# A change to a kernel

A Trainium2 kernel in raw Bass. Each change is traced through the code before it is run; then its result is given, and at the end why.

## The inputs

From the reference program:

~~~python
kernel_name = 'mk_recurrent_d2_jaxref_r8_7eb036'
~~~

The reference program's inputs, by name, type and shape:

~~~text
L0_attn_x: float32 [32, 256, 128]
L0_attn_Wq: float32 [128, 128]
L0_attn_Wk: float32 [128, 128]
L0_attn_Wv: float32 [128, 128]
L0_attn_Wo: float32 [128, 128]
L0_ffn_centroids: float32 [8, 128]
L0_ffn_ln_g: float32 [8, 128]
L0_ffn_ln_b: float32 [8, 128]
L0_ffn_W1: float32 [8, 128, 512]
L0_ffn_b1: float32 [8, 512]
L0_ffn_W2: float32 [8, 512, 128]
L0_ffn_b2: float32 [8, 128]
L1_attn_w_r: float32 [128, 128]
L1_attn_w_k: float32 [128, 128]
L1_attn_w_v: float32 [128, 128]
L1_attn_w_g: float32 [128, 128]
L1_attn_w_o: float32 [128, 128]
L1_attn_time_maa_k: float32 [128]
L1_attn_time_maa_v: float32 [128]
L1_attn_time_maa_r: float32 [128]
L1_attn_time_maa_g: float32 [128]
L1_attn_time_decay: float32 [16]
L1_attn_time_faaaa: float32 [16]
L1_attn_ln_g: float32 [128]
L1_attn_ln_b: float32 [128]
L1_ffn_gate_w: float32 [128, 8]
L1_ffn_gate_b: float32 [8]
L1_ffn_w1: float32 [8, 128, 512]
L1_ffn_b1: float32 [8, 512]
L1_ffn_w2: float32 [8, 512, 128]
L1_ffn_b2: float32 [8, 128]
~~~

## The kernel

This version passes the check below. Parts that the changes do not touch are left out, as marked.

~~~python
from collections import namedtuple
from contextlib import ExitStack
import concourse.bass as bass
from concourse import mybir
ALU = mybir.AluOpType
ACT = mybir.ActivationFunctionType
F32 = mybir.dt.float32
I32 = mybir.dt.int32
U32 = mybir.dt.uint32
AX = mybir.AxisListType
P = 128
B, L, D = 32, 256, 128
TOK = B * L
NT = TOK // P
GT = 4
G = NT // GT
GW = GT * P
E, F = 8, 512
FC = F // P
HEADS, HN = 16, 8
SLOT = 256
HALVES = SLOT // P
CHOICES = (1, 2)
TILES = tuple(TOK * c // SLOT + E - 1 for c in CHOICES)
MAXT = max(TILES)
THR = TOK // SLOT
ROW = D + 2
NO_TOKEN = 2 * TOK
FILL = 16
FILLS = tuple(-(-t * SLOT // (P * FILL)) for t in TILES)
YB = 4
# ... lines 32 to 37 stand in the diff
HUGE = 3.0e38
ENGINES = 5
WB = 4
COL_PARAMS = 16 * 11
PARAMS = 16 * 12
LOADS_BEFORE = ((0,) * WB, tuple((TILES[0] + WB - 1 - q) // WB for q in range(WB)))
CREDIT = 2
WORDS = 11012
C_B1 = (0, E * FC)
C_LNG = 2 * E * FC
C_LNB = C_LNG + E
C_CENT = C_LNB + E
C_MAA = C_CENT + E
C_GNG = C_MAA + 4
C_GNB = C_GNG + 1
class Steps:
# ... lines 54 to 63 left out
def program(nc, a, out):
    with ExitStack() as ctx:
# ... lines 66 to 69 left out
        X = sb("X", [P, NT, D])
        XN = sb("XN", [P, NT, D])
        S = sb("S", [P, NT, D])
        XN2 = sb("XN2", [P, NT, D])
        KV = [XN2[:, par * NT // 2:(par + 1) * NT // 2, :].rearrange("p a b -> p (a b)") for par in range(2)]
# ... lines 75 to 82 left out
        IE8 = sb("IE8", [P, E])
        ITHR = sb("ITHR", [P, THR])
        ITILE = sb("ITILE", [P, MAXT])
        TAG = sb("TAG", [P, NT, 2])
# ... lines 87 to 95 left out
        MX = sb("MX", [P, 2, NT])
        IDX = sb("IDX", [P, NT])
# ... lines 98 to 100 left out
        POSF = sb("POSF", [P, NT])
        POS = sb("POS", [P, 2, NT], U32)
        WTS = sb("WTS", [P, 3, NT])
# ... lines 104 to 148 left out
        LNS = [some(la, "ln_steps var_made sd_made rs_made xn_made xn_kept xn_turned xt_made logits_made lg_kept")
# ... lines 150 to 157 left out
        got = [sem(f"got{q}") for q in range(YB)]
        FF = [some(la, "turned xf_made h_made "
                       "hid_made y_made dst_steps b2_made par_made y_kept y_out0 y_out1") for la in range(2)]
        CB = [some(la, "u_steps u_made silu_made post_steps x_made") for la in range(2)]
# ... lines 162 to 166 left out
        def rounds(eng, first, count, body, ways=2, turns=1):
            with eng.Fori(0, count // (ways * turns)) as it:
                for u in range(ways * turns):
                    q = (first + u) % ways
                    body(it * (ways * turns) + (first + u), q, it * turns + (first + u) // ways)
        def tile_rounds(eng, first, end, body):
            start = first
# ... lines 174 to 176 left out
            rounds(eng, start, end - start, body, WB)
        def hold(eng, s, value):
            eng.wait_ge(s, value)
            eng.sem_inc(passed, 1)
# ... lines 181 to 185 left out
        def grp(arr, g):
            return arr[:, bass.ds(g * GT, GT), :]
# ... lines 188 to 197 left out
        t2 = carve(S[:].rearrange("p a d -> p (a d)"), NT * D // 2 - 512)
        LG = t2(NT, E)
        RA, RB, RC, RD = [t2(NT, E) for _ in range(4)]
        RTH = t2(E, THR)
        RTT = t2(MAXT, E)
        RONE = t2(NT)
        OH = [t2(NT, E) for _ in range(2)]
# ... lines 205 to 221 left out
        F_D = [t4(HALVES, ROW) for _ in range(WB)]
# ... lines 223 to 229 left out
        M_Y = [t7(PT, D) for _ in range(2)]
        M_W = [t7(PT, D) for _ in range(2)]
        M_N = [t7(PT, D) for _ in range(2)]
        M_T = [t7(PT, P) for _ in range(2)]
        M_ST = [t7(PT, 6) for _ in range(2)]
        M_SM = [t7(8, PT) for _ in range(2)]
        t5 = carve()
        C_Y = [t5(2 * GT, D) for _ in range(YB)]
        C_U = [t5(GT, D) for _ in range(2)]
        C_S = [t5(GT, D) for _ in range(2)]
        C_T = [t5(GT, D) for _ in range(2)]
# ... lines 241 to 258 left out
        def load_b2(sp, la):
            src = a[f"L{la}_ffn_b2"].rearrange("(o e) d -> o (e d)", o=1).to_broadcast([P, E * D])
            sp.dma_start(B2[:].rearrange("p e d -> p (e d)"), src).then_inc(b2_in, 16)
        def sp_attention_loads(sp, la, dst, sems, turned, src, ahead):
            sc = SC[la]
            n = 16 * GT * CHOICES[la]
            def load(i, par, use):
                hold(sp, turned, i + 1)
                sp.dma_start(dst[par], grp(XN, i)).then_inc(sems[par], 16)
            def stage(g, par, use, first=False):
                if not first:
                    hold(sp, (sc.sent0, sc.sent1)[par], n * use)
                sp.dma_start(STAGE[par][:, :, 0:D], grp(src, g)).then_inc((sc.staged0, sc.staged1)[par], 16)
# ... lines 272 to 279 left out
            rounds(sp, 2, G - 2 - ahead, both)
            for g in range(G - ahead, G):
                stage(g, g % 2, g // 2)
        def sp_experts(sp, la):
# ... lines 284 to 286 left out
            def load(t, q, use, first=False):
                e = sp.value_load(TE[0:1, bass.ds(t, 1)], min_val=0, max_val=E - 1)
                if not first:
# ... lines 290 to 292 left out
                if not first:
# ... lines 294 to 296 left out
                if not first:
# ... lines 298 to 303 left out
        def pool_send(pool, la, ahead):
            c, s = CHOICES[la], SC[la]
            sent = (s.sent0, s.sent1)
            def send(g, par, use, first=False):
# ... lines 308 to 311 left out
                if not first:
                    hold(pool, sent[par], use * 16 * GT * c)
                pool.tensor_copy(POS_ST[par][:, 0:c, :], POS[:, 0:c, bass.ds(g * GT, GT)]).then_inc(s.slots_staged, 1)
                pool.tensor_copy(STAGE[par][:, :, D:ROW], grp(TAG, g)).then_inc(s.slots_staged, 1)
# ... lines 316 to 326 left out
            rounds(pool, 2, G - 4, send)
# ... lines 328 to 331 left out
        def pool_store_y(pool, la):
            f = FF[la]
            def store(t, q, use):
                hold(pool, f.y_kept, t + CREDIT + 1)
                for h in range(HALVES):
                    pool.indirect_dma_start(
                        out=ybuf, out_offset=bass.IndirectOffsetOnAxis(ap=DST[:, q, h:h + 1], axis=0),
                        in_=F_Y[q % 2][:, h, :], in_offset=None).then_inc((f.y_out0, f.y_out1)[q % 2], 16)
            tile_rounds(pool, 0, TILES[la], store)
            pool.wait_ge(f.y_out0, 16 * HALVES * ((TILES[la] + 1) // 2))
            pool.wait_ge(f.y_out1, 16 * HALVES * (TILES[la] // 2))
        def weight(i, g):
            return WTS[:, i, bass.ds(g * GT, GT)].unsqueeze(2).to_broadcast([P, GT, D])
        def pool_combine(pool):
            def second_choice(g, q, use):
# ... lines 347 to 356 stand in the diff
                    hold(sp, CB[1].u_made, g - YB + 1)
                for i in range(CHOICES[1]):
                    rows = ybuf[i * TOK:(i + 1) * TOK, :].rearrange("(n p) d -> p n d", p=P)
                    sp.dma_start(C_Y[q][:, i * GT:(i + 1) * GT, :], rows[:, bass.ds(g * GT, GT), :]
                                 ).then_inc(got[q], 16)
            def store(g):
                hold(sp, CB[1].x_made, g + CREDIT + 1)
# ... lines 364 to 374 stand in the diff
            rows = ybuf[0:TOK, :].rearrange("(n p) d -> p n d", p=P)
            def fetch(i, par, use, first=False):
                if not first:
                    hold(sp, CB[0].silu_made, i - 1)
                sp.dma_start(M_Y[par], rows[:, bass.ds(i * PT, PT), :]).then_inc(got[par], 16)
            for i in range(2):
                fetch(i, i, 0, True)
            rounds(sp, 2, PAIRS - 2, fetch)
        def pair(arr, i):
            return arr[:, bass.ds(i * PT, PT), :]
        def pool_norm(pool):
            s = LNS[0]
            def apply(i, par, use):
                hold(pool, s.rs_made, i + 1)
                hold(pool, s.xn_kept, i + 1)
# ... lines 390 to 392 left out
                of_rows = lambda k: SM[par][:, k, DVE_TILES:GT].unsqueeze(2).to_broadcast([P, n, D])
                x = X[:, bass.ds((use + par * (G // 2)) * GT + DVE_TILES, n), :]
                pool.tensor_tensor(out, x, of_rows(0), ALU.subtract).then_inc(xp_made, 1)
                hold(pool, xp_made, 2 * i + 1)
                pool.tensor_tensor(out, out, of_rows(7), ALU.mult).then_inc(xp_made, 1)
            rounds(pool, 0, G, apply, turns=2)
        def pool_merge(pool):
            def add(i, par, use):
                hold(pool, got[par], 16 * (use + 1))
                pool.tensor_tensor(M_Y[par], M_Y[par], pair(XN, i), ALU.add).then_inc(CB[0].u_made, 1)
            def result(i, par):
                hold(pool, CB[0].post_steps, i + 1)
                pool.tensor_tensor(pair(X, i), pair(X, i), M_W[par], ALU.add).then_inc(CB[0].x_made, 1)
            def body(i, par, use):
                result(i - 1, 1 - par)
                add(i + 2, par, use + 1)
            add(0, 0, 0)
            add(1, 1, 0)
            add(2, 0, 1)
            body(1, 1, 0)
            rounds(pool, 2, PAIRS - 4, body)
            for i in range(PAIRS - 3, PAIRS):
                result(i, i % 2)
        def pe_norm(pe, la):
            s = LNS[la]
            router = GWT[:] if la else COLS[:, C_CENT:C_CENT + E]
            norm, turned, n = (M_N, M_T, PT) if la else (XN_ST, XT_ST, GT)
            steps, banks = NT // n, n // GT
# ... lines 421 to 431 left out
            def logits(i, par):
                pe.wait_ge(s.xt_made, i + CREDIT + 1)
                pe.wait_ge(s.lg_kept, i + 1)
# ... lines 435 to 438 left out
            def body(i, par, use):
                turn(i, par)
                logits(i - 1, 1 - par)
            turn(0, 0)
            rounds(pe, 1, steps - 2, body)
            body(steps - 1, 1, steps // 2 - 1)
            logits(steps - 1, 1)
        def pe_ranks(pe, la):
            r = RT[la]
            pe.wait_ge(r.onehot_made, 1)
            oh = RA.rearrange("p t e -> p (t e)")
# ... lines 450 to 452 left out
        def pe_linear_attention(pe):
# ... lines 454 to 499 left out
            def body(g, par, use, first=False, left=2):
                if left > 0:
                    project(g + 1, 1 - par)
                sums(g, par)
                if not first:
                    turn_back(g - 1)
                if left > 1:
                    turn(g + 2, par, use + 1)
                apply(g, par)
                if not first:
                    final(g - 1)
# ... lines 511 to 514 left out
            body(0, 0, 0, first=True)
            body(1, 1, 0)
            rounds(pe, 2, G - 4, body, turns=2)
# ... lines 518 to 521 left out
        def pe_experts(pe, la):
# ... lines 523 to 543 left out
            def result(t, q, use):
                par = q % 2
                pe.wait_ge(f.hid_made, t + CREDIT + 1)
                pe.wait_ge(f.y_kept, t + 1)
                for h in range(HALVES):
                    for c in range(FC):
                        last = pe.matmul(PS[:, 6 + par, h * D:(h + 1) * D], F_H[par][:, c, h * P:(h + 1) * P],
                                         F_W2[q][:, c, :], start=(c == 0), stop=(c == FC - 1))
                last.then_inc(f.y_made, 1)
            def body(t, q, use):
                turn(t + 1, (q + 1) % WB, use + (q + 1) // WB)
                hidden(t, q, use)
                result(t - 1, (q - 1) % WB, use + (q - 1) // WB)
# ... lines 557 to 561 left out
            for t in (n - 2, n - 1):
                result(t, t % WB, t // WB)
        def pe_recurrence(pe):
# ... lines 565 to 574 left out
            def project_kvr(g, first=False):
                pe.wait_ge(RW.mixed, g + 1)
                pe.wait_ge(RW.r_kept, g)
                if not first:
# ... lines 579 to 615 left out
            def body(g, par, use, has=(1, 1, 1, 1)):
                chunk(g, par, 0)
                chunk(g, par, 1)
                if has[2] and has[1]:
                    project_kvr(g + 1, not has[0])
                chunk(g, par, 2)
                if has[0]:
                    final(g - 2)
                if has[3]:
                    turn(g + 2, par, use + 1)
                chunk(g, par, 3)
                if has[2]:
                    project_g(g + 1)
                if has[1]:
                    turn_back(g - 1)
# ... lines 631 to 640 left out
        def all_groups(eng, body):
            body(0, 0, 0, (0, 0, 1, 1))
            body(1, 1, 0, (0, 1, 1, 1))
            rounds(eng, 2, G - 4, body, turns=2)
            body(G - 2, (G - 2) % 2, (G - 2) // 2, (1, 1, 1, 0))
            body(G - 1, (G - 1) % 2, (G - 1) // 2, (1, 1, 0, 0))
        def act_norm(act):
# ... lines 648 to 653 left out
            def keep(i, par, use):
                hold(act, s.xn_made, i + 1)
                hold(act, xp_made, 2 * i + 2)
                nc.scalar.activation(grp(XN, use + par * (G // 2)), XN_ST[par], ACT.Copy).then_inc(s.xn_kept, 1)
# ... lines 658 to 668 left out
            def body(i, par, use):
                root(i, par, BOTH_COLS)
                second(i - 1, 1 - par, use + par - 1)
                keep(i - 1, 1 - par, use + par - 1)
# ... lines 673 to 679 left out
            rounds(act, 3, G - 4, body, turns=2)
# ... lines 681 to 687 left out
        def act_merge(act):
            b, s = CB[0], LNS[1]
            act.sem_inc(b.x_made, CREDIT)
            act.sem_inc(s.xn_kept, CREDIT)
            act.sem_inc(s.xt_made, CREDIT)
            def silu(i, par):
                act.wait_ge(b.u_made, i + 1)
                act.wait_ge(b.x_made, i + 1)
# ... lines 696 to 706 left out
            def body(i, par, use):
                silu(i + 1, 1 - par)
                keep(i - 3, 1 - par)
                root(i - 1, 1 - par)
# ... lines 711 to 715 left out
            rounds(act, 3, PAIRS - 4, body)
# ... lines 717 to 722 left out
        def act_linear_attention(act):
# ... lines 724 to 737 left out
            def keep_s(g):
                hold(act, AT.s_made, g + CREDIT + 1)
                nc.scalar.activation(grp(S, g), PS[:, 7, :].rearrange("p (a d) -> p a d", d=D), ACT.Copy
                                     ).then_inc(AT.s_kept, 1)
            def body(g, par, use, first=False, left=2):
                if left > 0:
                    exps(g + 1, 1 - par)
                if not first:
                    keep_out(g - 1)
                if left > 1:
                    keep_turned(g + 2, par)
                if not first:
                    keep_s(g - 1)
# ... lines 751 to 756 left out
            body(0, 0, 0, first=True)
            body(1, 1, 0)
            rounds(act, 2, G - 4, body, turns=2)
# ... lines 760 to 766 left out
            def body(t, q, use):
                par = q % 2
                act.wait_ge(f.h_made, t + CREDIT + 1)
                act.wait_ge(f.par_made, t + 1)
                act.wait_ge(f.y_made, t + 1)
                for c in range(FC):
                    last = nc.scalar.activation(
                        F_H[par][:, c, :], PS[:, 2 + 2 * par + c // 2, (c % 2) * SLOT:(c % 2 + 1) * SLOT],
                        func, bias=F_PAR[par][:, c:c + 1])
                last.then_inc(f.hid_made, 1)
            tile_rounds(act, 0, TILES[la], body)
        def act_combine(act):
            b = CB[1]
            def body(g, par, use):
                act.wait_ge(b.u_made, g + 1)
                act.wait_ge(b.x_made, g + 1)
                nc.scalar.activation(C_S[par], C_U[par], ACT.Silu).then_inc(b.silu_made, 1)
            rounds(act, 0, G, body)
        def act_recurrence(act):
# ... lines 786 to 798 left out
            def gates(g, par, first=False):
                act.wait_ge(RW.g_made, g + 1)
                if not first:
# ... lines 802 to 814 left out
            def keep_s(g):
                hold(act, RW.s_made, g + 1)
                nc.scalar.activation(grp(S, g), PS[:, 2, :].rearrange("p (a d) -> p a d", d=D), ACT.Copy
                                     ).then_inc(RW.s_kept, 1)
            def body(g, par, use, has=(1, 1, 1, 1)):
                if has[2]:
                    keep_kvr(g + 1, 1 - par)
                if has[1]:
                    squares(g - 1)
                    roots(g - 1)
                if has[0]:
                    keep_s(g - 2)
                if has[3]:
                    keep_turned(g + 2, par)
                if has[1]:
                    affine(g - 1)
                if has[2]:
                    gates(g + 1, 1 - par, not has[1])
# ... lines 833 to 845 left out
        def variance_stages(v, s, k, st, sm):
            def sums():
                v.wait_ge(s.ln_steps, k.all())
                v.tensor_tensor(sm[:, 0, :], st[:, :, 1], st[:, :, 4], ALU.add).then_inc(s.ln_steps, k.one())
                v.tensor_tensor(sm[:, 1, :], st[:, :, 1], st[:, :, 4], ALU.subtract)
                v.tensor_tensor(sm[:, 2, :], st[:, :, 2], st[:, :, 5], ALU.add).then_inc(s.ln_steps, k.one())
            def squares():
                v.wait_ge(s.ln_steps, k.all())
                v.scalar_tensor_tensor(out=sm[:, 3, :], in0=sm[:, 1, :], scalar=D / 4.0, in1=sm[:, 1, :],
                                       op0=ALU.mult, op1=ALU.mult).then_inc(s.ln_steps, k.one())
                v.tensor_scalar(sm[:, 0, :], sm[:, 0, :], 0.5, None, ALU.mult).then_inc(s.ln_steps, k.one())
            def both():
                v.wait_ge(s.ln_steps, k.all())
                v.tensor_tensor(sm[:, 4, :], sm[:, 2, :], sm[:, 3, :], ALU.add).then_inc(s.ln_steps, k.one())
            def variance():
                v.wait_ge(s.ln_steps, k.all())
                v.tensor_scalar(sm[:, 5, :], sm[:, 4, :], 1.0 / D, LN_EPS, ALU.mult, ALU.add
                                ).then_inc(s.var_made, 1)
            return sums, squares, both, variance
        def dve_norm(v):
            s = LNS[0]
            k = Steps(s.ln_steps, 6)
            v.sem_inc(s.lg_kept, CREDIT)
            def moments(i, par, use, cols):
# ... lines 870 to 873 left out
                if cols.start == 0:
                    v.wait_ge(x_in[par], 16 * (use + 1))
                    for j in range(GT):
                        last = v.bn_stats(ST[par][:, j, :], row(X, use + par * (G // 2), j))
# ... lines 878 to 886 left out
            def second_bias(i, par):
                hold(v, s.rs_made, i + 1)
                v.scalar_tensor_tensor(out=SM[par][:, 4, N_COLS], in0=SM[par][:, 0, N_COLS], scalar=-1.0,
                                       in1=SM[par][:, 7, N_COLS], op0=ALU.mult, op1=ALU.mult
                                       ).then_inc(nb_made, 1)
            def apply(i, par, use, j):
# ... lines 893 to 896 left out
                ins = v.tensor_scalar(XN_ST[par][:, j, :], row(X, use + par * (G // 2), j),
                                      SM[par][:, 0, j:j + 1], SM[par][:, 7, j:j + 1], ALU.subtract, ALU.mult)
                if j == DVE_TILES - 1:
                    ins.then_inc(s.xn_made, 1)
            def step(of_stats=None, of_norm=None):
                stages = (None,) * GT
                if of_stats:
                    i, par, use, cols = of_stats
                    moments(i, par, use, cols)
                    stages = variance_stages(v, s, k, ST[par][:, cols, :], SM[par][:, :, cols])
                if of_norm:
                    i, par, use, cols = of_norm
                    inverses(i, par, cols)
                for j in range(GT):
                    if stages[j]:
                        stages[j]()
                    if of_norm and j == 0 and cols.stop == 2 * GT:
                        second_bias(i, par)
                    if of_norm and cols.start == 0 and j < DVE_TILES:
                        apply(i, par, use, j)
            def logits(i, par, use):
                hold(v, s.logits_made, i + CREDIT + 1)
                v.tensor_copy(grp(LG, use + par * (G // 2)),
                              PS[:, 4 + par, 0:GT * E].rearrange("p (t e) -> p t e", e=E)).then_inc(s.lg_kept, 1)
            def body(i, par, use):
                step((i, par, use, BOTH_COLS), (i - 1, 1 - par, use + par - 1, BOTH_COLS))
                logits(i - 3, 1 - par, use + par - 2)
            half = G // 2
            step((0, 0, 0, X_COLS))
            step((1, 1, 0, X_COLS), (0, 0, 0, X_COLS))
            step((2, 0, 1, BOTH_COLS), (1, 1, 0, X_COLS))
            rounds(v, 3, G - 4, body, turns=2)
            body(G - 1, 1, half - 1)
            step((G, 0, half, N_COLS), (G - 1, 1, half - 1, BOTH_COLS))
            step((G + 1, 1, half, N_COLS), (G, 0, half, N_COLS))
# ... lines 932 to 938 stand in the diff
            def gated(i, par):
                hold(v, b.silu_made, i + 1)
                v.tensor_tensor(M_W[par], M_W[par], pair(S, i), ALU.mult).then_inc(b.post_steps, 1)
            def moments(i, par):
                k.at(i)
                if not (isinstance(i, int) and i < 2):
                    hold(v, s.xn_made, i - 1)
                hold(v, b.x_made, i + CREDIT + 1)
                for j in range(PT):
                    last = v.bn_stats(M_ST[par][:, j, :], row(X, 2 * i, j))
                last.then_inc(s.ln_steps, k.one())
            def inverses(i, par):
                v.wait_ge(s.sd_made, i + 1)
                v.reciprocal(M_SM[par][:, 7, :], M_SM[par][:, 6, :]).then_inc(s.rs_made, 1)
            def apply(i, par, j):
# ... lines 954 to 957 left out
                ins = v.tensor_scalar(M_N[par][:, j, :], row(X, 2 * i, j), M_SM[par][:, 0, j:j + 1],
                                      M_SM[par][:, 7, j:j + 1], ALU.subtract, ALU.mult)
                if j == PT - 1:
                    ins.then_inc(s.xn_made, 1)
            def logits(i, par):
                hold(v, s.logits_made, i + CREDIT + 1)
                v.tensor_tensor(pair(LG, i), PS[:, 4 + par, 0:PT * E].rearrange("p (t e) -> p t e", e=E),
                                GB[:].unsqueeze(1).to_broadcast([P, PT, E]), ALU.add).then_inc(s.lg_kept, 1)
            def body(i, par, use, has=(1, 1, 1, 1)):
                other = 1 - par
                stages = (None,) * 4
                if has[0]:
                    gated(i, par)
                if has[1]:
                    moments(i - 1, other)
                    stages = variance_stages(v, s, k, M_ST[other], M_SM[other])
                if has[2]:
                    inverses(i - 2, par)
                for j in range(4):
                    if stages[j]:
                        stages[j]()
                    if has[2]:
                        apply(i - 2, par, 2 * j)
                        apply(i - 2, par, 2 * j + 1)
                if has[3]:
                    logits(i - 4, par)
            body(0, 0, 0, (1, 0, 0, 0))
            body(1, 1, 0, (1, 1, 0, 0))
            body(2, 0, 1, (1, 1, 1, 0))
            body(3, 1, 1, (1, 1, 1, 0))
# ... lines 988 to 993 stand in the diff
            c, r = CHOICES[la], RT[la]
            k = Steps(r.rt_steps)
# ... lines 996 to 1016 stand in the diff
                    v.tensor_tensor(RA, OH[0], OH[1], ALU.add).then_inc(r.onehot_made, 1)
                    v.tensor_tensor(WTS[:, 2, :], MX[:, 1, :], MX[:, 0, :], ALU.subtract).then_inc(r.w_exp, 1)
                step(v.memset(RONE, 1.0))
            def weights():
                v.wait_ge(r.w_exp, 2)
                step(v.tensor_scalar(WTS[:, 0, :], WTS[:, 2, :], 1.0, None, ALU.add))
                step(v.reciprocal(WTS[:, 0, :], WTS[:, 0, :]))
                step(v.tensor_tensor(WTS[:, 1, :], WTS[:, 2, :], WTS[:, 0, :], ALU.mult))
            def keep_ranks():
                v.wait_ge(r.ranks_made, 1)
                v.tensor_copy(RD.rearrange("p t e -> p (t e)"), PS[:, 4, :])
                ins = v.tensor_copy(RB.rearrange("p t e -> p (t e)"), PS[:, 5, :])
                ins.then_inc(ranks_kept, 1)
                v.wait_ge(ranks_kept, la + 1)
            def running_totals():
                for e in range(E):
                    last = v.tensor_tensor_scan(RC[:, :, e], RONE, RB[:, :, e], 0.0, ALU.mult, ALU.add)
                step(last)
            def begins():
                step(v.tensor_copy(CNT[:, 0, :], RC[:, NT - 1, :]))
                step(v.tensor_tensor(RTH, CNT[:, 0, :].unsqueeze(2).to_broadcast([P, E, THR]),
                                     ITHR[:].unsqueeze(1).to_broadcast([P, E, THR]), ALU.is_gt))
                step(v.tensor_reduce(CNT[:, 1, :], RTH, AX.X, ALU.add))
                step(v.tensor_tensor_scan(CNT[:, 2, :], RONE[:, 0:E], CNT[:, 1, :], 0.0, ALU.mult, ALU.add))
                step(v.tensor_tensor(CNT[:, 3, :], CNT[:, 2, :], CNT[:, 1, :], ALU.subtract))
                step(v.tensor_scalar(CNT[:, 3, :], CNT[:, 3, :], float(SLOT), None, ALU.mult))
            def slots():
                step(v.tensor_tensor(RC, RC, RB, ALU.subtract))
                step(v.tensor_tensor(RC, RD, RC, ALU.add))
                step(v.tensor_tensor(RC, RC, CNT[:, 3, :].unsqueeze(1).to_broadcast([P, NT, E]), ALU.add))
                for i in range(c):
                    step(v.tensor_tensor(RD, RC, OH[i], ALU.mult))
                    step(v.tensor_reduce(POSF[:], RD, AX.X, ALU.add))
                    if i + 1 < c:
                        step(v.tensor_copy(POS[:, i, :], POSF[:]))
                    else:
                        v.tensor_copy(POS[:, i, :], POSF[:]).then_inc(slots_made, 1)
            def tiles():
                step(v.tensor_tensor(RTT, ITILE[:].unsqueeze(2).to_broadcast([P, MAXT, E]),
                                     CNT[:, 2, :].unsqueeze(1).to_broadcast([P, MAXT, E]), ALU.is_ge))
# ... lines 1057 to 1069 stand in the diff
                v.wait_ge(AT.ek_made, g + 1)
                v.tensor_scalar(A_E, A_E, 1.0, None, ALU.min).then_inc(AT.phi_steps, kp.one())
                v.wait_ge(AT.eq_made, g + 1)
                v.tensor_scalar(A_E2, A_E2, 1.0, None, ALU.min).then_inc(AT.phi_steps, kp.one())
                v.wait_ge(AT.phi_steps, kp.all() - 1)
                v.scalar_tensor_tensor(out=A_KF[par], in0=kv[:, :, 0, :], scalar=0.0, in1=A_E,
                                       op0=ALU.max, op1=ALU.add)
                v.wait_ge(AT.phi_steps, kp.all())
                v.scalar_tensor_tensor(out=A_QF[par], in0=PS[:, 1, :], scalar=0.0,
                                       in1=A_E2.rearrange("p a b -> p (a b)"), op0=ALU.max, op1=ALU.add
                                       ).then_inc(AT.phi_made, 1)
            def mask(g):
                v.wait_ge(AT.aug_made, g + 1)
                v.tensor_tensor(A_M, PS[:, 4, :].rearrange("p (s c) -> p s c", s=2)[:, :, 0:D + HEADS],
                                BLOCK[:].unsqueeze(1).to_broadcast([P, 2, D + HEADS]), ALU.mult
                                ).then_inc(AT.masked, 1)
            def divide(g):
                ko.at(g)
                v.wait_ge(AT.num_made, g + 1)
                v.tensor_scalar(A_DD, A_DEN, DEN_EPS, None, ALU.add).then_inc(AT.out_steps, ko.one())
# ... lines 1090 to 1092 left out
                v.tensor_tensor(A_O.rearrange("p t (h m) -> p t h m", m=HN),
                                A_NUM.rearrange("p t (h m) -> p t h m", m=HN),
                                A_DD.unsqueeze(3).to_broadcast([P, GT, HEADS, HN]), ALU.mult
                                ).then_inc(AT.out_made, 1)
            def body(g, par, use, final_group=False):
                mask(g)
                if not final_group:
                    phi(g + 1, 1 - par)
                divide(g)
            phi(0, 0)
            keep_ranks()
            body(0, 0, 0)
            running_totals()
            body(1, 1, 0)
            begins()
            body(2, 0, 1)
            slots()
            body(3, 1, 1)
            tiles()
            v.wait_ge(toep_cut, HEADS)
            for g in (4, 5):
                body(g, g % 2, g // 2)
                for h in range((g - 4) * HEADS // 2, (g - 3) * HEADS // 2):
                    v.scalar_tensor_tensor(out=TOEP[:, h, 0:P], in0=IDENT[:], scalar=TU[:, h:h + 1],
                                           in1=TOEP[:, h, 0:P], op0=ALU.mult, op1=ALU.add)
            rounds(v, 6, G - 8, body, turns=2)
            body(G - 2, 0, G // 2 - 1)
            body(G - 1, 1, G // 2 - 1, final_group=True)
        def dve_experts(v, la):
# ... lines 1122 to 1125 left out
            def destinations(t, q, use):
# ... lines 1127 to 1130 left out
                number, first = F_D[q][:, :, D], F_D[q][:, :, D + 1]
# ... lines 1132 to 1135 left out
                v.tensor_tensor(c, first, TEF[:, bass.ds(t, 1)].to_broadcast([P, HALVES]), ALU.not_equal
                                ).then_inc(f.dst_steps, kd.one())
                v.wait_ge(f.dst_steps, kd.all())
                v.scalar_tensor_tensor(out=c, in0=c, scalar=float(TOK), in1=number, op0=ALU.mult, op1=ALU.add
# ... lines 1140 to 1142 left out
            def inputs(t, q, use):
# ... lines 1144 to 1156 left out
                if la == 0:
                    v.tensor_scalar(F_X[par], ps, F_PAR[par][:, FC:FC + 1], F_PAR[par][:, FC + 1:FC + 2],
                                    ALU.mult, ALU.add).then_inc(f.xf_made, 1)
# ... lines 1160 to 1168 left out
            def result(t, q, use):
                par = q % 2
                v.wait_ge(f.y_made, t + CREDIT + 1)
                v.wait_ge(f.b2_made, t + 1)
                v.wait_ge(f.dst_steps, kd.per * (t + 1))
                if not (isinstance(t, int) and t < 2):
                    v.wait_ge((f.y_out0, f.y_out1)[par], 16 * HALVES * (2 * use + q // 2))
                ps = PS[:, 6 + par, 0:SLOT].rearrange("p (h d) -> p h d", d=D)
                v.tensor_tensor(F_Y[par], ps, F_B2[par].unsqueeze(1).to_broadcast([P, HALVES, D]), ALU.add
                                ).then_inc(f.y_kept, 1)
            def body(t, q, use):
                e = inputs(t + 1, (q + 1) % WB, use + (q + 1) // WB)
                result(t - 1, (q - 1) % WB, use + (q - 1) // WB)
                out_bias(e, t + 1, (q + 1) % 2)
# ... lines 1183 to 1185 left out
            for t in (n - 2, n - 1):
                result(t, t % WB, t // WB)
        def dve_combine(v):
            b = CB[1]
            ku = Steps(b.u_steps, 1)
            v.sem_inc(b.x_made, CREDIT)
            def first_choice(g, q, use):
                ku.at(g)
                v.wait_ge(got[q], GOT_BEFORE[q] + 16 * CHOICES[1] * (use + 1))
                if not (isinstance(g, int) and g < 2):
                    hold(v, b.silu_made, g - 1)
                v.tensor_tensor(C_U[q % 2], C_Y[q][:, 0:GT, :], weight(0, g), ALU.mult
                                ).then_inc(b.u_steps, ku.one())
            def total(g, q):
                v.wait_ge(b.u_steps, ku.all())
                v.wait_ge(w1_made, g + 1)
                v.tensor_tensor(C_U[q % 2], C_U[q % 2], C_Y[q][:, GT:2 * GT, :], ALU.add).then_inc(b.u_made, 1)
            def gated(g, par):
                hold(v, b.silu_made, g + 1)
# ... lines 1205 to 1213 stand in the diff
                if not first:
# ... lines 1215 to 1229 stand in the diff
            last.then_inc(RW.pad_zeroed, 1)
            v.wait_ge(RW.pad_zeroed, 1)
            v.sem_inc(RW.prod_made, CREDIT)
            def differences(g, par):
                v.wait_ge(RW.xt_made, g + 1)
                v.wait_ge(RW.mixed, g)
                v.tensor_tensor(R_XX.rearrange("p (s t) -> p s t", s=2), R_XT[par][:, :, 0:L],
                                R_XT[par][:, :, 1:L + 1], ALU.subtract).then_inc(RW.mix_steps, 1)
            def mixes(g, par):
                v.wait_ge(RW.g_made, g)
                v.wait_ge(RW.mix_steps, g + 1)
                for i in range(4):
                    last = v.scalar_tensor_tensor(out=R_MIX[:, i, :].rearrange("p (s t) -> p s t", s=2),
                                                  in0=R_XX.rearrange("p (s t) -> p s t", s=2),
                                                  scalar=COLS[:, C_MAA + i:C_MAA + i + 1],
                                                  in1=R_XT[par][:, :, 1:L + 1], op0=ALU.mult, op1=ALU.add)
                last.then_inc(RW.mixed, 1)
            def products(g, par, c):
# ... lines 1248 to 1255 left out
                v.tensor_tensor(prod, ps, r.unsqueeze(3).to_broadcast([P, HEADS, HN, HN]), ALU.mult
                                ).then_inc(RW.prod_made, 1)
            def total(g, par, c):
                v.wait_ge(RW.prod_made, 4 * g + c + 1 + CREDIT)
                v.tensor_reduce(R_Y[par][:, c * P:(c + 1) * P].rearrange("p (a m) -> p a m", m=HN),
                                R_P[c % 2].rearrange("p (a n m) -> p a m n", n=HN, m=HN), AX.X, ALU.add
                                ).then_inc(RW.red_made, 1)
            def means(g, par):
                kc.at(g)
                v.wait_ge(RW.red_made, 4 * g + 4)
                v.tensor_reduce(R_SM[:, 0, :], R_Y[par].rearrange("p (a m) -> p a m", m=HN), AX.X, ALU.add
                                ).then_inc(RW.gn_steps, kc.one())
            def center(g, par):
                v.wait_ge(RW.gn_steps, kc.all())
                v.wait_ge(RW.yg_made, g)
                v.scalar_tensor_tensor(out=R_YC.rearrange("p (a m) -> p a m", m=HN),
                                       in0=R_SM[:, 0, :].unsqueeze(2).to_broadcast([P, 64, HN]),
                                       scalar=-1.0 / HN, in1=R_Y[par].rearrange("p (a m) -> p a m", m=HN),
                                       op0=ALU.mult, op1=ALU.add).then_inc(RW.sq_in, 1)
            def sum_squares(g):
                v.wait_ge(RW.sq_made, g + 1)
                v.tensor_reduce(R_SM[:, 1, :], R_SQ.rearrange("p (a m) -> p a m", m=HN), AX.X, ALU.add
# ... lines 1278 to 1281 left out
            def normalize(g):
                v.wait_ge(RW.gn_steps, kc.all())
                v.tensor_tensor(R_YN.rearrange("p t (h m) -> p h t m", m=HN),
                                R_YC.rearrange("p (h t m) -> p h t m", t=GT, m=HN),
                                R_SM[:, 3, :].rearrange("p (h t) -> p h t", t=GT).unsqueeze(3)
                                .to_broadcast([P, HEADS, GT, HN]), ALU.mult).then_inc(RW.yn_made, 1)
            def gate(g, par):
# ... lines 1289 to 1291 left out
                v.tensor_tensor(R_YG, R_YA, R_G[par], ALU.mult).then_inc(RW.yg_made, 1)
            def body(g, par, use, has=(1, 1, 1, 1)):
                before, other = has[1], 1 - par
                if has[2] and before:
                    mixes(g + 1, other)
                if before:
                    means(g - 1, other)
                products(g, par, 0)
                if before:
                    center(g - 1, other)
                total(g, par, 0)
                products(g, par, 1)
                if before:
                    sum_squares(g - 1)
                total(g, par, 1)
                products(g, par, 2)
                if before:
                    inverses(g - 1)
                total(g, par, 2)
                if before:
                    normalize(g - 1)
                products(g, par, 3)
                total(g, par, 3)
                if before:
# ... lines 1316 to 1326 stand in the diff
            running_totals()
            begins()
            slots()
            tiles()
            all_groups(v, body)
            means(G - 1, (G - 1) % 2)
            center(G - 1, (G - 1) % 2)
            sum_squares(G - 1)
            inverses(G - 1)
            normalize(G - 1)
            gate(G - 1, (G - 1) % 2)
        block = ctx.enter_context(nc.Block())
        @block.sync
        def _(sp):
            row = lambda n: a[n].rearrange("(o d) -> o d", o=1)
            sp.dma_start(TD[:], row("L1_attn_time_decay").to_broadcast([P, HEADS])).then_inc(td_in, 16)
            for par in range(2):
                g = par * (G // 2)
                sp.dma_start(grp(X, g), x_dram[:, g * GT:(g + 1) * GT, :]).then_inc(x_in[par], 16)
# ... lines 1346 to 1353 left out
            def load_x(i, par, use):
                sp.wait_ge(x_in[par], 16 * use)
                g = use + par * (G // 2)
                sp.dma_start(grp(X, g), x_dram[:, bass.ds(g * GT, GT), :]).then_inc(x_in[par], 16)
            rounds(sp, 2, G - 2, load_x)
# ... lines 1359 to 1363 left out
            sp.dma_start(GB[:], row("L1_ffn_gate_b").to_broadcast([P, E])).then_inc(params_in, 16)
            sp.dma_start(TU[:], row("L1_attn_time_faaaa").to_broadcast([P, HEADS])).then_inc(params_in, 16)
# ... lines 1366 to 1386 left out
        def _(pool):
# ... lines 1388 to 1392 left out
            made(pool.affine_select(out=IDENT[:], in_=ONES[:], compare_op=ALU.is_equal, fill=0.0, base=0,
# ... lines 1394 to 1406 left out
            made(pool.iota(IE8[:], [[1, E]], base=-E, channel_multiplier=0, allow_small_or_imprecise_dtypes=True))
# ... lines 1408 to 1415 left out
            made(pool.iota(TAG[:, :, 0], [[P, NT]], base=0, channel_multiplier=1,
# ... lines 1417 to 1436 left out
            def kv_products(g, par):
# ... lines 1438 to 1440 left out
                pool.tensor_tensor(
                    KV[par].rearrange("p (a n m) -> p a n m", n=HN, m=HN),
                    R_K.rearrange("p (a n) -> p a n", n=HN).unsqueeze(3).to_broadcast([P, 64, HN, HN]),
                    R_V.rearrange("p (a m) -> p a m", m=HN).unsqueeze(2).to_broadcast([P, 64, HN, HN]),
                    ALU.mult).then_inc(RW.kv_made, 1)
# ... lines 1446 to 1487 left out
            barrier(act, 4)
            act_recurrence(act)
            barrier(act, 5)
            act_experts(act, 1, ACT.Gelu)
            barrier(act, 6)
            act_combine(act)
        @block.vector
        def _(v):
            v.memset(ROWS, 0.0).then_inc(rows_zeroed, 1)
            v.memset(EMPTY, 0.0).then_inc(rows_zeroed, 1)
            v.wait_ge(lw_made, 1)
            v.tensor_scalar(LW[:], LW[:], 1.0e4, -1.0, ALU.min, ALU.mult).then_inc(lw_made, 1)
            dve_norm(v)
            barrier(v, 1)
            dve_linear_attention(v)
# ... lines 1503 to 1511 stand in the diff
            dve_combine(v)
_INS = ['L0_attn_x', 'L0_attn_Wq', 'L0_attn_Wk', 'L0_attn_Wv', 'L0_attn_Wo', 'L0_ffn_centroids', 'L0_ffn_ln_g',
        'L0_ffn_ln_b', 'L0_ffn_W1', 'L0_ffn_b1', 'L0_ffn_W2', 'L0_ffn_b2', 'L1_attn_w_r', 'L1_attn_w_k',
        'L1_attn_w_v', 'L1_attn_w_g', 'L1_attn_w_o', 'L1_attn_time_maa_k', 'L1_attn_time_maa_v',
        'L1_attn_time_maa_r', 'L1_attn_time_maa_g', 'L1_attn_time_decay', 'L1_attn_time_faaaa', 'L1_attn_ln_g',
        'L1_attn_ln_b', 'L1_ffn_gate_w', 'L1_ffn_gate_b', 'L1_ffn_w1', 'L1_ffn_b1', 'L1_ffn_w2', 'L1_ffn_b2']
def kernel(**inputs):
    import numpy as _np
    import concourse.bacc as _bacc
    from concourse import mybir as _mybir
    from concourse.bass_utils import run_bass_kernel_spmd as _run
    nc = _bacc.Bacc("TRN2", target_bir_lowering=False, num_devices=1)
    arrays, args = {}, {}
    for name in _INS:
        arr = _np.ascontiguousarray(inputs[name])
# ... lines 1527 to 1532 left out
~~~

## The check

Each version is built for the chip and then run in the instruction-level simulator with its race detector on. The run must end, and the outputs must be finite and agree with the reference within bounds. A version can fail by a data race, a semaphore race, a deadlock, NaN or inf, wrong values, a read of memory that it has not written, or a refusal by the build. The simulator fills memory that was never written with NaN and refuses most reads of bytes that still belong to an earlier tile. The race detector takes semaphore waits and drains, with what follows from them, as order. Queue order serves between TensorE's matmuls and transposes, except in the row-tile case below; on another engine it does not order a compute instruction's write after an earlier compute instruction's read, whatever the distance. It also counts as data races, when nothing orders them, two engines on one PSUM bank and 32-partition quadrant, reads included; two matmuls from different row tiles of one tiling mode into one bank and quadrant; and two Pool instructions in which different Q7 cores both read or both write the same 16 partitions, the cores being counted from each operand's start partition. A wait on an engine's compute instruction covers its earlier compute instructions. Most reads of SBUF or PSUM bytes last written under another tensor's name are refused, padding included.

## Change 1, to the kernel above

~~~diff
--- before.py
+++ after.py
@@ -32,6 +32,7 @@
 DVE_TILES = 2
 PT, PAIRS = 2 * GT, G // 2
 GOT_BEFORE = (16 * PAIRS // 2,) * 2 + (0,) * 2
+CHOSEN_EARLY = NT - 2 * PT
 LN_EPS = 1e-5
 DEN_EPS = 1e-6
 GN_EPS = 1e-5 * 64
@@ -347,10 +348,19 @@
                 hold(pool, got[q], GOT_BEFORE[q] + 16 * CHOICES[1] * (use + 1))
                 y = C_Y[q][:, GT:2 * GT, :]
                 pool.tensor_tensor(y, y, weight(1, g), ALU.mult).then_inc(w1_made, 1)
+            def result(g, par):
+                hold(pool, CB[1].post_steps, g + 1)
+                pool.tensor_tensor(grp(X, g), C_T[par], grp(X, g), ALU.add).then_inc(CB[1].x_made, 1)
+            def body(g, q, use):
+                second_choice(g, q, use)
+                result(g - 2, q % 2)
             second_choice(0, 0, 0)
-            rounds(pool, 1, G - YB, second_choice, YB)
-            for g in range(G - YB + 1, G):
-                second_choice(g, g % YB, g // YB)
+            second_choice(1, 1, 0)
+            body(2, 2, 0)
+            rounds(pool, 3, G - YB, body, YB)
+            body(G - 1, YB - 1, G // YB - 1)
+            for g in (G - 2, G - 1):
+                result(g, g % 2)
         def sp_fetch_y(sp):
             def fetch(g, q, use, first=False):
                 if not first:
@@ -364,11 +374,14 @@
                 sp.dma_start(out_dram[:, bass.ds(g * GT, GT), :], grp(X, g)).then_inc(out_done, 16)
             def body(g, q, use):
                 fetch(g, q, use)
-                store(g - YB)
+                store(g - YB - 1)
             for g in range(YB):
                 fetch(g, g, 0, True)
-            rounds(sp, YB, G - YB, body, YB)
-            for g in range(G - YB, G):
+            fetch(YB, 0, 1)
+            rounds(sp, YB + 1, G - 2 * YB, body, YB)
+            for g in range(G - YB + 1, G):
+                body(g, g % YB, g // YB)
+            for g in range(G - YB - 1, G):
                 store(g)
             sp.wait_ge(out_done, 16 * G)
         def sp_fetch_pairs(sp):
@@ -932,7 +945,7 @@
             step(None, (G + 1, 1, half, N_COLS))
             for i in (G - 3, G - 2, G - 1):
                 logits(i, i % 2, i // 2)
-        def dve_merge(v):
+        def dve_merge(v, choose):
             b, s = CB[0], LNS[1]
             k = Steps(s.ln_steps, 6)
             v.sem_inc(s.lg_kept, CREDIT)
@@ -988,6 +1001,8 @@
             rounds(v, 4, PAIRS - 4, body)
             body(PAIRS, 0, 0, (0, 1, 1, 1))
             body(PAIRS + 1, 1, 0, (0, 0, 1, 1))
+            v.wait_ge(s.lg_kept, CREDIT + CHOSEN_EARLY // PT)
+            choose(0, CHOSEN_EARLY)
             logits(PAIRS - 2, 0)
             logits(PAIRS - 1, 1)
         def dve_route(v, la):
@@ -996,21 +1011,24 @@
             def step(ins):
                 ins.then_inc(r.rt_steps, k.one())
                 v.wait_ge(r.rt_steps, k.all())
-            ie = IE8[:].unsqueeze(1).to_broadcast([P, NT, E])
-            wide = lambda ap: ap.unsqueeze(2).to_broadcast([P, NT, E])
-            def choose():
+            def choose(first, n):
+                cut = lambda ap: ap[:, first:first + n]
+                ie = IE8[:].unsqueeze(1).to_broadcast([P, n, E])
+                wide = lambda ap: cut(ap).unsqueeze(2).to_broadcast([P, n, E])
                 for i in range(c):
-                    step(v.tensor_reduce(MX[:, i, :], LG, AX.X, ALU.max))
-                    step(v.tensor_tensor(RA, LG, wide(MX[:, i, :]), ALU.is_equal))
-                    step(v.scalar_tensor_tensor(out=RB, in0=RA, scalar=float(-E), in1=ie, op0=ALU.mult, op1=ALU.add))
-                    step(v.tensor_reduce(IDX[:], RB, AX.X, ALU.min))
-                    step(v.tensor_scalar(IDX[:], IDX[:], float(E), None, ALU.add))
+                    step(v.tensor_reduce(cut(MX[:, i, :]), cut(LG), AX.X, ALU.max))
+                    step(v.tensor_tensor(cut(RA), cut(LG), wide(MX[:, i, :]), ALU.is_equal))
+                    step(v.scalar_tensor_tensor(out=cut(RB), in0=cut(RA), scalar=float(-E), in1=ie,
+                                                op0=ALU.mult, op1=ALU.add))
+                    step(v.tensor_reduce(cut(IDX), cut(RB), AX.X, ALU.min))
+                    step(v.tensor_scalar(cut(IDX), cut(IDX), float(E), None, ALU.add))
                     if i == 0:
-                        v.tensor_scalar(TAG[:, :, 1], IDX[:], float(E), None, ALU.add)
-                    step(v.tensor_tensor(OH[i], ie, wide(IDX[:]), ALU.is_equal))
+                        v.tensor_scalar(cut(TAG[:, :, 1]), cut(IDX), float(E), None, ALU.add)
+                    step(v.tensor_tensor(cut(OH[i]), ie, wide(IDX), ALU.is_equal))
                     if i + 1 < c:
-                        step(v.scalar_tensor_tensor(out=LG, in0=OH[i], scalar=-HUGE, in1=LG,
+                        step(v.scalar_tensor_tensor(out=cut(LG), in0=cut(OH[i]), scalar=-HUGE, in1=cut(LG),
                                                     op0=ALU.mult, op1=ALU.add))
+            def chosen():
                 if c == 1:
                     v.tensor_copy(RA, OH[0]).then_inc(r.onehot_made, 1)
                 else:
@@ -1057,13 +1075,14 @@
                 step(v.tensor_reduce(TEF[:], RTT, AX.X, ALU.add))
                 step(v.tensor_scalar(TEF[:], TEF[:], float(E - 1), None, ALU.min))
                 step(v.tensor_copy(TE[:], TEF[:]))
-            return choose, weights, keep_ranks, running_totals, begins, slots, tiles
+            return choose, chosen, weights, keep_ranks, running_totals, begins, slots, tiles
         def dve_linear_attention(v):
             kp, ko = Steps(AT.phi_steps, 2), Steps(AT.out_steps, 2)
             for par in range(2):
                 v.memset(A_VA[par][:, :, D:D + HEADS], 1.0)
-            choose, _, keep_ranks, running_totals, begins, slots, tiles = dve_route(v, 0)
-            choose()
+            choose, chosen, _, keep_ranks, running_totals, begins, slots, tiles = dve_route(v, 0)
+            choose(0, NT)
+            chosen()
             def phi(g, par):
                 kp.at(g)
                 kv = PS[:, 2:4, :].rearrange("p b (j c d) -> p (b j) c d", c=2, d=D)
@@ -1205,9 +1224,6 @@
                 if not (isinstance(g, int) and g < 2):
                     hold(v, b.x_made, CREDIT + g - 1)
                 v.tensor_tensor(C_T[par], C_S[par], grp(S, g), ALU.mult).then_inc(b.post_steps, 1)
-            def result(g, par):
-                hold(v, b.post_steps, g + 1)
-                v.tensor_tensor(grp(X, g), C_T[par], grp(X, g), ALU.add).then_inc(b.x_made, 1)
             def body(g, q, use, first=False, final_group=False):
                 if not final_group:
                     first_choice(g, q, use)
@@ -1215,15 +1231,13 @@
                     gated(g - 1, (q - 1) % 2)
                 if not final_group:
                     total(g, q)
-                if not first:
-                    result(g - 1, (q - 1) % 2)
             body(0, 0, 0, first=True)
             body(1, 1, 0)
             body(2, 2, 0)
             rounds(v, 3, G - YB, body, YB)
             body(G - 1, YB - 1, G // YB - 1)
             body(G, 0, G // YB, final_group=True)
-        def dve_recurrence(v):
+        def dve_recurrence(v, route):
             kc = Steps(RW.gn_steps, 2)
             for par in range(2):
                 last = v.memset(R_XT[par][:, :, 0:1], 0.0)
@@ -1316,11 +1330,12 @@
                     gate(g - 1, other)
                 if has[3]:
                     differences(g + 2, par)
-            choose, weights, keep_ranks, running_totals, begins, slots, tiles = dve_route(v, 1)
+            choose, chosen, weights, keep_ranks, running_totals, begins, slots, tiles = route
             differences(0, 0)
             mixes(0, 0)
             differences(1, 1)
-            choose()
+            choose(CHOSEN_EARLY, NT - CHOSEN_EARLY)
+            chosen()
             mixes(1, 1)
             weights()
             keep_ranks()
@@ -1503,9 +1518,10 @@
             barrier(v, 2)
             dve_experts(v, 0)
             barrier(v, 3)
-            dve_merge(v)
+            route = dve_route(v, 1)
+            dve_merge(v, route[0])
             barrier(v, 4)
-            dve_recurrence(v)
+            dve_recurrence(v, route)
             barrier(v, 5)
             dve_experts(v, 1)
             barrier(v, 6)
~~~

### Trace

**Step 1. Hunks in order.**
- Constant: `CHOSEN_EARLY = NT - 2 * PT` = 64 - 16 = 48.
- `pool_combine`: adds `result` on Pool (C_T, X, `post_steps`, `x_made`) and a new loop shape.
- `sp_fetch_y`: the store now lags the fetch by 5 groups instead of 4.
- `dve_merge(v, choose)`: adds a wait on `lg_kept` and `choose(0, 48)` before the last two `logits`.
- `dve_route`: `choose` takes a tile range over LG, RA, RB, MX, IDX, TAG, OH. `chosen` takes the tail.
- `dve_linear_attention`: calls `choose(0, NT)` and then `chosen()`.
- `dve_combine`: `result` is removed.
- `dve_recurrence(v, route)`: chooses tiles 48..63 and then calls `chosen()`.
- Vector block: `route` is made once, before the merge.

**Step 2. Trip counts on Pool.** G = 16 and YB = 4. The straight calls are `second_choice` 0 and 1, then `body(2, 2, 0)` with result 0. `rounds(pool, 3, 12, body, YB)` has 12/4 = 3 trips over g = 3..14. At g = 3, q = 3 and use = 0, giving result 1. At g = 4, q = 0 and use = 1, giving result 2. At g = 14, q = 2 and use = 3, giving result 12. `body(15, 3, 3)` gives result 13, and results 14 and 15 follow. That makes sixteen choices and sixteen results. `q % 2` equals the parity of g, hence of g-2, so C_T's half is right.

**Step 3. Trip counts on SP.** Fetches 0..3 come first, then `fetch(YB, 0, 1)` waits `u_made >= 1`. `rounds(sp, 5, 8, body, YB)` has two trips over g = 5..12, storing 0..7. The loop over 13..15 stores 8..10, and `range(11, 16)` stores the rest. Sixteen stores meet `out_done, 16 * G`.

**Step 4. Can C_T be overwritten while Pool reads it?** `gated(g)` on DVE holds `x_made >= CREDIT + g - 1`. With the credit of 2, that is g-1 results, numbers 0..g-2. At g = 2 the value is 3, so result 0 is done. At g = 15 it is 16, so result 13 is done. Groups 0 and 1 have fresh halves. In the other direction, result g holds `post_steps >= g + 1`. Both directions are ordered by semaphores.

**Step 5. C_S and C_U after the DVE block was removed.** ACT at g waits `x_made >= g + 1`, hence result g-2, which itself waited for `gated(g-2)`, the last reader of `C_S[par]`. `first_choice(g)` holds `silu_made >= g - 1`; silu g-2 had waited `u_made` g-1, so `total(g-2)` and its read of C_U are covered. The removed DVE `hold` on `post_steps` guarded only the moved instruction's own read.

**Step 6. X itself.** Pool adds into `grp(X, g)` in place, with all operands in SBUF, starting at partition 0 and spanning 128 partitions. Each Q7 core therefore keeps to its own 16 partitions. The preceding Pool instruction writes C_Y, not X or C_T. SP's store waits `x_made >= g + 3`: results 0..g complete, the last being g's. Earlier accesses of X lie before the barrier ahead of `dve_combine`. The GPSIMD page's stale-read warning concerns cross-core reads, which do not occur here.

**Step 7. Does x_made become ambiguous with two incrementing engines?** DVE adds 2 at the start of `dve_combine`. Pool's first increment needs `post_steps >= 1`, which DVE raises from `gated(0)`, later in its own stream. ACT's values 1 and 2 are met by the credit, and every value from 3 up by one particular Pool result. Pool's own results are a chain on one engine.

**Step 8. Is there a cycle in the combine?** In a middle trip, g = 8, DVE `gated(7)` needs silu 7 and results 0..5. Result 5 on Pool stands after `second_choice(7)`, which needs fetch 7. SP's fetch 7 needs `u_made >= 4`, that is `total(3)`, and comes after `store(1)`. All of these are older work. DVE `total(8)` needs `second_choice(8)`, preceded on Pool by result 5, which needs `gated(5)` from DVE body 6. SP's `store(3)` after fetch 8 needs result 3, which follows `second_choice(5)`. At the end, `gated(15)` needs result 13, which follows `second_choice(15)`. Every dependency points backwards.

**Step 9. Value of the new merge wait.** PAIRS = 8. `rounds(v, 4, 4)` runs logits 0..3, `body(8)` runs logits 4, and `body(9)` runs logits 5. `lg_kept` is 2 + 6 = 8, and the wait is `CREDIT + 48 // 8` = 8. It can be met, and only once logits 5 has completed. Tiles 0..47 are exactly pairs 0..5. PE's logits 7 waits `lg_kept >= 8`, already true, so PE does not depend on what follows `choose`.

**Step 10. Does choose trample S while the merge still needs it?** LG, RA and the rest are carved from S with the argument 3584. The carve helper is left out; if that is the start, LG takes S tiles 28..31, RA starts at 32, and the total of 4472 words ends at 8056 of 8192. `gated` reads `pair(S, i)`, with the last at i = 7 in `body(7)`. `choose` now writes those bytes in the same phase on the same engine, so queue order alone would not serve. The wait is on logits 5, issued after `gated(7)`, and a wait on a compute instruction covers its engine's earlier compute instructions. Wherever the carve starts, all DVE reads of S are finished. Printed merge code on Pool touches M_Y, XN, X and M_W; the unseen ACT lines are not guessed at.

**Step 11. Overlap with the last logits.** `logits(6)` and `logits(7)` write LG tiles 48..63. The early `choose` reads and masks only 0..47 through `cut(LG)`. Its last instruction is a `step` with a wait, so nothing of it remains in flight. The later `choose(48, 16)` runs after barrier 4.

**Step 12. Shapes.** `ie` is [P, n, E], and `wide` cuts before unsqueezing, so `wide(IDX)` is [P, n, E]. `cut(IDX)` slices the handle into an AP. `cut(TAG[:, :, 1])` is [P, n]. The reduce goes from [P, n, E] to [P, n]. All bounds lie within 64.

**Step 13. State across the two calls.** OH and MX for 0..47 must survive until `chosen` and `slots`. Barrier 4, `differences` and `mixes` lie between; they write R_XX and R_MIX. ACT's `keep_s(0)` writes S group 0, far from these tiles even under the carve above, and needs recurrence work that DVE issues in `all_groups`. `chosen` then rewrites RA whole from both OH, all step-waited. `k` is one `Steps` object shared through `route`, with no loop around its calls, so the counts continue.

**Step 14. TAG and IDX in the merge phase.** Layer 0's `pool_send` reads TAG column 1, and its rows must have arrived for layer 0's experts, before barrier 3. The early write follows that barrier. Layer 1's send uses POS, which `slots` makes later. MX is written for both choices over both ranges before `chosen` subtracts. Layer 0's call pair emits the former sequence.

**Step 15. Weighing.** No fault was found. The riskiest new access is the early `choose` writing RA and OH over S that `gated` has just read. `v.wait_ge(s.lg_kept, CREDIT + CHOSEN_EARLY // PT)` closes it. What remains is the unprinted ACT and barrier code. The forecast is a pass.

Verdict before the run: it passes the check (chance of passing: 88 in 100).

### Result

The version passed the check.

## Why change 1 passed

A near version failed with a data race:

~~~text
RaceCondition: Single-core race (core 0)
READ(S) without proper synchronization with prior op WRITE(S) which is DVE instruction #999, but this READ is only synchronized with DVE instructions through #990.
Prior Instruction I-7290 : DVE TensorTensor out=[dt.float32@S_set+3904:[[8192, 128], [1, 64]]] in=[dt.float32@PS_set+2560:[[4096, 128], [1, 64]], dt.float32@GB_set:[[8, 128], [0, 8], [1, 8]]] op=AluOpType.add  update:S[lg_kept_1]++1
Current Instruction I-7291 : DVE TensorReduce out=[dt.float32@MX_set:[[128, 128], [1, 48]]] in=[dt.float32@S_set+3584:[[8192, 128], [8, 48], [1, 8]]] op=AluOpType.max axis=AxisListType.X  update:S[rt_steps_1]++1
~~~

From that version to this one:

~~~diff
--- before.py
+++ after.py
@@ -1002,4 +1002,5 @@
             body(PAIRS, 0, 0, (0, 1, 1, 1))
             body(PAIRS + 1, 1, 0, (0, 0, 1, 1))
+            v.wait_ge(s.lg_kept, CREDIT + CHOSEN_EARLY // PT)
             choose(0, CHOSEN_EARLY)
             logits(PAIRS - 2, 0)
~~~

The easiest break was the first read of the early `choose(0, CHOSEN_EARLY)`, issued right behind the `logits` call of the last pair it reads. LG starts at S+3584. The write in the message, at S+3904, lies 320 words in and covers 64 words, so it is LG tiles 40..47: pair 5, written by `logits` from `body(PAIRS + 1, 1, 0, (0, 0, 1, 1))`. I-7291 reduces tiles 0..47 into MX, so it reads those words.

The near version lacked only `v.wait_ge(s.lg_kept, CREDIT + CHOSEN_EARLY // PT)`. Its read was ordered only through DVE #990, while the write was #999. In the passing version the wait asks for 2 + 48 // 8 = 8, which the credit of 2 and the six increments of pairs 0..5 reach exactly. The last of these sits on I-7290's instruction.

The deciding rule is that Vector program order does not make a read after a write safe. The message applies it, and the Vector engine page states it for the chip as well, with stale reads measured there. The same wait covers the earlier `gated` reads of S, which RA and OH overlay. Pairs 6 and 7 write tiles 48..63, outside the early range, and `choose(CHOSEN_EARLY, NT - CHOSEN_EARLY)` follows `barrier(v, 4)`.

The trace in hindsight. The forecast was right. Step 9 decided it: value 8, reached only after pair 5, with tiles 0..47 being pairs 0..5. Step 15 ranked the writes over S's old data as riskiest; the near run broke on the fresh LG read, which the same wait closes.

Step 6 is false in "The preceding Pool instruction writes C_Y, not X or C_T": before `result(14)` and `result(15)` the preceding Pool instruction is `result(13)` and `result(14)`, each writing another group of X. No conflict follows.

Step 10 took 3584, the value of the printed argument, as the carve start only on a condition, because the `carve` helper is left out; the message's LG address confirms it. Steps 13 and 14 leaned on barriers whose code is left out. The pass settles, in the simulator, the doubt about unseen ACT lines; the chip is not run.

To carry over. When a computation is moved up to directly follow its producers on the Vector engine, check that a semaphore wait covers the last producer whose bytes it reads, and count credits and increments up to that one.
